# A change to a kernel

A Trainium2 kernel in raw Bass. Each change is traced through the code before it is run; then its result is given, and at the end why.

## The inputs

From the reference program:

~~~python
kernel_name = 'mk_prb_d1_jaxref_r8_3d02a6'
~~~

The reference program's inputs, by name, type and shape:

~~~text
L0_attn_x: float32 [2, 2048, 128]
L0_attn_W_in: float32 [128, 512]
L0_attn_b_in: float32 [512]
L0_attn_W_x: float32 [256, 32]
L0_attn_b_x: float32 [32]
L0_attn_W_dt: float32 [256, 256]
L0_attn_b_dt: float32 [256]
L0_attn_W_out: float32 [256, 128]
L0_attn_b_out: float32 [128]
L0_attn_A_log: float32 [256, 16]
L0_attn_D_param: float32 [256]
L0_ffn_router_w: float32 [128, 8]
L0_ffn_router_b: float32 [8]
L0_ffn_routed_w1: float32 [8, 128, 64]
L0_ffn_routed_w3: float32 [8, 128, 64]
L0_ffn_routed_w2: float32 [8, 64, 128]
L0_ffn_shared_w1: float32 [2, 128, 64]
L0_ffn_shared_w3: float32 [2, 128, 64]
L0_ffn_shared_w2: float32 [2, 64, 128]
~~~

## The kernel

This version passes the check below. Parts that the changes do not touch are left out, as marked.

~~~python
import concourse.bass as bass
from concourse import mybir
from contextlib import ExitStack
F32 = mybir.dt.float32
BF16 = mybir.dt.bfloat16
U32 = mybir.dt.uint32
ALU = mybir.AluOpType
ACT = mybir.ActivationFunctionType
EXP_LN_SET = "natural_log_exp_and_others"
P = 128
BATCH, SEQ, D = 2, 2048, 128
INNER, STATES = 256, 16
KD = INNER // P
EXPERTS, SHARED, H = 8, 2, 64
EPT = P // H
RT = EXPERTS // EPT
ET = (EXPERTS + SHARED) // EPT
CHUNK = 512
NT = CHUNK // P
CHUNKS = BATCH * SEQ // CHUNK
CPB = SEQ // CHUNK
PARTS = 3
BC = 2 * STATES
SPREAD = PARTS * (BC + EXPERTS)
EPS = 1e-5
BIG = 3.4028234e38
POOL_B = [s for s in range(STATES) if s % 2 == 1]
DVE_B = [s for s in range(STATES) if s not in POOL_B]
POOL_B_LAST = [5, 11]
C_RING, Y_RING, B_RING, BX_DVE_RING, BX_POOL_RING, H_RING = 4, 4, 4, 4, 4, 8
assert len(POOL_B) % BX_POOL_RING == 0 and len(DVE_B) % BX_DVE_RING == 0
N_FIRST, N_WEIGHTS, N_SMALL = 5, 11, 4 + PARTS
ACT_STEPS, DVE_STEPS = 2 * 4, 2 * 2
SLOT = {"T0": 6, "R0": 7, "Z0": 8, "Z1": 8, "Z2": 9, "Z3": 9, "O0": 10, "A0": 10, "X0": 11, "D0": 12, "O1": 12,
        "D1": 13, "A1": 13, "O2": 14, "O3": 14, "A2": 15, "A3": 16, "A4": 17, "M0": 19, "M1": 19,
        "G0": 20, "M2": 20, "G1": 21, "G2": 21, "M3": 21, "G3": 22, "M4": 22}
JOBS = list(SLOT)
JOB_BANKS = 3
while len(JOBS) % JOB_BANKS:
    JOBS.append("--")
BANK = {job: i % JOB_BANKS for i, job in enumerate(JOBS)}
LOAD_B, SPREAD_B, BX, DECAY, SCAN, LOAD_C, TIMES_C, SUM = 1, 0, -1, -3, -4, -4, -6, -8
STATS, RSTD, NORM, FINISH_Y, TOP2, DIFF, RATIO, TOTAL, GATES, SILU_XZ = 2, 2, 4, 7, 8, 8, 9, 10, 10, 10
SAVE_BC, REST_1, PART_2, REST_2, DTU, SILU_UP, RESIDUAL = 13, 13, 14, 15, 15, 19, 8
LOAD_X, LOAD_RESIDUAL, SEND = 6, 0, 15
class Chunk:
    def __init__(self, k, turn=None):
        self.k, self.turn, self.parity = k, turn, k % 2
    def __add__(self, d):
        return Chunk(self.k + d, self.turn)
    def count(self, per, more):
        v = per * self.k + more
        return v if self.turn is None else self.turn * (2 * per) + v
    @property
    def index(self):
        return self.count(1, 0)
    def since(self, k):
        return self.turn is not None or self.k >= k
    @property
    def pool_b(self):
        return POOL_B_LAST if self.turn is None and self.k == CHUNKS - 1 else POOL_B
    @property
    def dve_b(self):
        return [s for s in range(STATES) if s not in self.pool_b]
    @property
    def first(self):
        return self.turn is None and self.k == 0
    @property
    def real(self):
        return self.turn is not None or 0 <= self.k < CHUNKS
class Steps:
    def __init__(self):
        self.n, self.turn, self.per = 0, None, 0
    def next(self):
        self.n += 1
        return self.n if self.turn is None else self.turn * self.per + self.n
    def enter(self, turn, per):
        self.turn, self.per, self.base = turn, per, self.n
    def leave(self, turns):
        assert self.n - self.base == self.per, (self.n - self.base, self.per)
        self.n, self.turn = self.base + turns * self.per, None
def job_before(n, job):
    i = JOBS.index(job) - JOB_BANKS
    while True:
        m = n if i >= 0 else n + -1
        before = JOBS[i % len(JOBS)]
        if before == "--" or not job_lives(m, before):
            i -= JOB_BANKS
            if m.turn is None and m.k < 0:
                return None
            if i < -len(JOBS):
                return None
            continue
        return m, before
def job_lives(n, job):
    return n.turn is not None or (0 <= n.k - 2 < CHUNKS if job[0] == "O" else n.real)
def at_state(c, slot, ahead):
    return c + (slot + ahead) // STATES, (slot + ahead) % STATES
def mixed_layer_program(nc, x, W_in, b_in, W_x, b_x, W_dt, b_dt, W_out, b_out, A_log, D_param,
                        router_w, router_b, routed_w1, routed_w3, routed_w2,
# ... lines 101 to 104 left out
    with ctx:
        def sb(name, shape, dt=F32):
            return ctx.enter_context(nc.sbuf_tensor(name, shape, dt))
        def pb(name, shape):
            return ctx.enter_context(nc.psum_tensor(name, shape, F32))
        def sem(name):
            return ctx.enter_context(nc.semaphore(name))
        w_in = sb("w_in", [P, 2 * INNER])
        w_x3 = sb("w_x3", [P, KD, PARTS * BC])
# ... lines 114 to 116 left out
        w1 = sb("w1", [P, EXPERTS + SHARED, H])
# ... lines 118 to 121 left out
        bias_dt = sb("bias_dt", [P, KD])
# ... lines 123 to 125 left out
        a_log = sb("a_log", [P, KD, STATES])
        a_neg = sb("a_neg", [P, KD, STATES])
        ident = sb("ident", [P, P])
        selector = sb("selector", [SPREAD, STATES + RT, P], BF16)
# ... lines 130 to 157 left out
        xz = sb("xz", [P, 2, 2 * KD, CHUNK])
# ... lines 159 to 165 left out
        dtu = sb("dtu", [P, 2, KD, CHUNK])
# ... lines 167 to 169 left out
        h_ring = sb("h_ring", [P, KD, H_RING, CHUNK])
        bx_dve = sb("bx_dve", [P, BX_DVE_RING, KD, CHUNK])
        bx_pool = sb("bx_pool", [P, BX_POOL_RING, KD, CHUNK])
        b_sb = sb("b_sb", [P, B_RING, CHUNK])
# ... lines 174 to 176 left out
        decay_ps = pb("decay_ps", [P, KD, CHUNK])
        b_ps = pb("b_ps", [P, CHUNK])
# ... lines 179 to 181 left out
        s_weights = sem("weights_loaded")
        s_small = sem("small_loaded")
        s_selector = sem("selector_made")
# ... lines 185 to 211 left out
        s_silu = sem("silu_done")
# ... lines 213 to 218 left out
        s_parts = sem("parts_ready")
# ... lines 220 to 222 left out
        s_dt = sem("dt_ready")
        s_dtu = sem("dtu_ready")
# ... lines 225 to 227 left out
        s_Bps = sem("b_spread")
        s_Gps = sem("gate_spread")
        s_saved = sem("bc_saved")
        s_Bsb = [sem(f"b_loaded_{i}") for i in range(B_RING)]
# ... lines 232 to 247 left out
        block = ctx.enter_context(nc.Block())
        def whole_run(eng, main, steps=None, per=0, first=1, last=CHUNKS - 2):
            chunks = [Chunk(k) for k in range(-1, CHUNKS + 1)]
            pairs = (last - first + 1) // 2
# ... lines 252 to 263 left out
        def _(sp):
            def load_x(c):
                if c.since(2):
                    sp.wait_ge(s_xn, c.count(1, -1))
                sp.dma_start(x_t[:, c.parity], x_v[c.index]).then_inc(s_x[c.parity], 16)
            def load_residual(c):
                if c.since(1):
                    sp.wait_ge(s_sent, c.count(16, 0))
                sp.dma_start(x_res[:], x_v[c.index]).then_inc(s_res, 16)
            def send(c):
                sp.wait_ge(s_out, c.count(NT, NT))
                sp.dma_start(out_v[c.index], out_sb[:]).then_inc(s_sent, 16)
            def save_bc(n):
                sp.wait_ge(s_xdbl, n.count(1, 1))
                sp.dma_start(bc_rows[n.parity], rest[0:BC, :]).then_inc(s_saved, 16)
            def load_b(c, s):
                k = c.pool_b.index(s)
                if k == 0 and c.turn is None:
                    sp.wait_ge(s_saved, c.count(16, 16))
                if k >= B_RING or c.since(1):
                    sp.wait_ge(s_bxp, c.count(len(POOL_B), k + 1 - B_RING))
                sp.dma_start(b_sb[:, k % B_RING], bc_rows[c.parity, s:s + 1, :].to_broadcast([P, CHUNK])
                             ).then_inc(s_Bsb[k % B_RING], 16)
            def load_c(c, s):
                if s >= C_RING or c.since(1):
                    sp.wait_ge(s_hc, c.count(STATES, s + 1 - C_RING))
                sp.dma_start(c_sb[:, s % C_RING],
                             bc_rows[c.parity, STATES + s:STATES + s + 1, :].to_broadcast([P, CHUNK])
                             ).then_inc(s_Csb[s % C_RING], 16)
            def main(c):
                n = c + 1
                for slot in range(STATES):
                    if slot == SEND and (c + -1).real:
                        send(c + -1)
                    d, s = at_state(c, slot, LOAD_B)
                    if d.real and s in d.pool_b:
                        load_b(d, s)
                    d, s = at_state(c, slot, LOAD_C)
                    if d.real:
                        load_c(d, s)
                    if slot == SAVE_BC and n.real:
                        save_bc(n)
                    if slot == LOAD_X and (n + 1).real and (n + 1).since(2):
                        load_x(n + 1)
                    if slot == LOAD_RESIDUAL and (c + -1).real:
                        load_residual(c + -1)
            load_x(Chunk(0))
            sp.dma_start(ident[:], ident_c).then_inc(s_ident, 16)
            for dst, src in [
                (w_r[:], router_w), (w_in[:], W_in), (iota[:], iota_c),
                (w1[:, 0:EXPERTS, :], routed_w1.rearrange("e d h -> d e h")),
                (w1[:, EXPERTS:, :], shared_w1.rearrange("e d h -> d e h")),
            ]:
                sp.dma_start(dst, src).then_inc(s_first, 16)
            for dst, src in [
                (rows[:], rows_c), (part_mask[:], part_mask_c),
                (w_dt[:], W_dt.rearrange("(k p) n -> p k n", p=P)),
                (w3[:, 0:EXPERTS, :], routed_w3.rearrange("e d h -> d e h")),
                (w3[:, EXPERTS:, :], shared_w3.rearrange("e d h -> d e h")),
                (keep[:], keep_c), (d_par[:], D_param),
                (bias_out[:], b_out.rearrange("(a d) -> a d", a=1).to_broadcast([P, D])),
                (w_out[:], W_out.rearrange("(k p) n -> p k n", p=P)),
                (w2[:, 0:RT, :], routed_w2.rearrange("(j e) h d -> (e h) j d", e=EPT)),
                (w2[:, RT, :], shared_w2.rearrange("e h d -> (e h) d")),
            ]:
                sp.dma_start(dst, src).then_inc(s_weights, 16)
            load_x(Chunk(1))
            whole_run(sp, main, first=2, last=CHUNKS - 3)
            sp.wait_ge(s_sent, 16 * CHUNKS)
            sp.wait_ge(s_saved, 16 * CHUNKS)
        @block.gpsimd
        def _(pool):
            def inverse_deviation(n):
                pool.wait_ge(s_stats, n.count(1, 1))
                pool.tensor_tensor(minus_mean[:], mean_var[:, :, 0], minus_one[:], ALU.mult)
                pool.tensor_tensor(var_eps[:], mean_var[:, :, 1], eps[:], ALU.add).then_inc(s_vareps, 1)
                pool.wait_ge(s_vareps, n.count(1, 1))
                pool.tensor_tensor(rstd[:], var_eps[:], minus_half[:], ALU.pow).then_inc(s_rstd, 1)
                pool.wait_ge(s_rstd, n.count(1, 1))
                pool.tensor_tensor(shift[:], minus_mean[:], rstd[:], ALU.mult).then_inc(s_shift, 1)
            def wide(ap):
                return ap.unsqueeze(3).to_broadcast([P, NT, 2, EXPERTS])
            def second_less_first(n):
                pool.wait_ge(s_top, n.count(1, 1))
                pool.tensor_tensor(diff[:], top[:, :, 1], top[:, :, 0], ALU.subtract).then_inc(s_diff, 1)
                pool.tensor_copy(top_f[:], top_at[:, :, 0:2]).then_inc(s_diff, 1)
            def gates(n):
                pool.wait_ge(s_gate1, n.count(1, 1))
                pool.tensor_tensor(gate[:, :, 1], ratio[:], gate[:, :, 0], ALU.mult).then_inc(s_gate2, 1)
                pool.wait_ge(s_gate2, n.count(1, 1))
                pool.tensor_tensor(pick[:], pick[:], wide(gate[:]), ALU.mult).then_inc(s_pick, 1)
                pool.wait_ge(s_pick, n.count(1, 1))
                for q in range(PARTS):
                    ins = pool.tensor_tensor(gates3[:, :, q], pick[:, :, 0], pick[:, :, 1], ALU.add)
                ins.then_inc(s_gates, 1)
            def make_selectors():
                pool.wait_ge(s_weights, 16 * N_WEIGHTS)
                pool.tensor_copy(selector[:, 0:STATES], rows[:, 0:STATES].unsqueeze(2).to_broadcast([SPREAD, STATES, P])
                                 ).then_inc(s_selector, 1)
                pool.tensor_copy(selector[:, STATES:].rearrange("r j (e h) -> r (j e) h", e=EPT),
                                 rows[:, STATES:].unsqueeze(2).to_broadcast([SPREAD, EXPERTS, H])).then_inc(s_selector, 1)
            def dt_times_u(n):
                pool.wait_ge(s_dt, n.count(KD, KD))
                pool.tensor_tensor(dtu[:, n.parity], dt[:, n.parity], xz[:, n.parity, 0:KD],
                                   ALU.mult).then_inc(s_dtu, 1)
            def residual_plus_bias(c):
                pool.wait_ge(s_res, c.count(16, 16))
                pool.tensor_tensor(x_res[:], x_res[:], bias_out[:].unsqueeze(1).to_broadcast([P, NT, D]),
                                   ALU.add).then_inc(s_resid, 1)
            def bx(c, s):
                k = c.pool_b.index(s)
                if k == 0:
                    pool.wait_ge(s_dtu, c.count(1, 1))
                loads = len(POOL_B) // B_RING
                pool.wait_ge(s_Bsb[k % B_RING], c.count(16 * loads, 16 * (k // B_RING + 1)))
                before = (c.pool_b if k >= BX_POOL_RING else POOL_B)[k - BX_POOL_RING]
                if k >= BX_POOL_RING:
                    pool.wait_ge(s_scan, c.count(KD * STATES, KD * (before + 1)))
                elif c.since(1):
                    pool.wait_ge(s_scan, c.count(KD * STATES, KD * (before + 1 - STATES)))
                pool.tensor_tensor(bx_pool[:, k % BX_POOL_RING], dtu[:, c.parity],
                                   b_sb[:, k % B_RING].unsqueeze(1).to_broadcast([P, KD, CHUNK]),
                                   ALU.mult).then_inc(s_bxp, 1)
            def h_times_c(c, s):
                loads = STATES // C_RING
                pool.wait_ge(s_Csb[s % C_RING], c.count(16 * loads, 16 * (s // C_RING + 1)))
                pool.wait_ge(s_scan, c.count(KD * STATES, KD * (s + 1)))
                if s >= Y_RING or c.since(1):
                    pool.wait_ge(s_sum, c.count(STATES, s + 1 - Y_RING))
                pool.tensor_tensor(hc[:, s % Y_RING], h_ring[:, :, s % H_RING],
                                   c_sb[:, s % C_RING].unsqueeze(1).to_broadcast([P, KD, CHUNK]),
                                   ALU.mult).then_inc(s_hc, 1)
            def main(c):
                for slot in range(STATES):
                    n = c + 1
                    d, s = at_state(c, slot, BX)
                    if d.real and s in d.pool_b:
                        bx(d, s)
                    if slot == RSTD and n.real:
                        inverse_deviation(n)
                        if n.first:
                            make_selectors()
                    if slot == DIFF and n.real:
                        second_less_first(n)
                    if slot == GATES and n.real:
                        gates(n)
                    if slot == DTU and n.real:
                        dt_times_u(n)
                    d, s = at_state(c, slot, TIMES_C)
                    if d.real:
                        h_times_c(d, s)
                    if slot == RESIDUAL and (c + -1).real:
                        residual_plus_bias(c + -1)
            for q in range(PARTS):
                pool.dma_start(bias_x3[q * BC:(q + 1) * BC, :], b_x.rearrange("(n a) -> n a", a=1)
                               ).then_inc(s_biasx, 16)
            pool.memset(minus_half[:], -0.5).then_inc(s_half, 1)
# ... lines 421 to 425 left out
        def _(act):
            steps = Steps()
            def normalise(n):
                act.wait_ge(s_shift, n.count(1, 1))
                for t in range(NT):
                    ins = nc.scalar.activation(xn[:, t], x_t[:, n.parity, t], ACT.Identity,
                                               scale=rstd[:, t:t + 1], bias=shift[:, t:t + 1])
                ins.then_inc(s_xn, 1)
            def transposed_rows(n):
                act.wait_ge(s_T, n.count(1, 1))
                nc.scalar.copy(xn_t[:], job_ps[BANK["T0"]][:]).then_inc(s_xnT, 1)
            def decay_rates():
                act.wait_ge(s_small, 16 * N_SMALL)
                nc.scalar.activation(a_neg[:], a_log[:], ACT.Exp).then_inc(s_a, 1)
                act.wait_ge(s_a, 1)
                nc.scalar.activation(a_neg[:], a_neg[:], ACT.Copy, scale=-1.0).then_inc(s_a, 1)
            def input_projection(n, m):
                if m == 0 and n.since(2):
                    act.wait_ge(s_yz, n.count(1, -1))
                if m == 0 and n.first:
                    decay_rates()
                act.wait_ge(s_Z, n.count(2 * KD, m + 1))
                nc.scalar.activation(xz[:, n.parity, m], job_ps[BANK[f"Z{m}"]][:], ACT.Identity,
                                     bias=bias_in[:, m:m + 1]).then_inc(s_xz, 1)
            def expert_up(n, j):
                act.wait_ge(s_A, n.count(ET, j + 1))
                nc.scalar.copy(up[:, j], job_ps[BANK[f"A{j}"]][:]).then_inc(s_up, 1)
            def first_part(n):
                if n.first:
                    act.wait_ge(s_biasx, 16 * PARTS)
                    act.wait_ge(s_nobias, 1)
                act.wait_ge(s_X, n.count(1, 1))
                nc.scalar.activation(rest[:], job_ps[BANK["X0"]][0:SPREAD, :], ACT.Identity,
                                     bias=bias_x3[:, 0:1]).then_inc(s_xdbl, 1)
                act.wait_ge(s_xdbl, n.count(1, 1))
                nc.scalar.copy(part[:], rest[:]).then_inc(s_p1, 1)
            def second_part(n):
                act.wait_ge(s_r1, n.count(1, 1))
                nc.scalar.copy(part[:], rest[:]).then_inc(s_p2, 1)
            def softplus_begin(n, k):
                ps = job_ps[BANK[f"D{k}"]]
                act.wait_ge(s_D, n.count(KD, k + 1))
                nc.scalar.activation(soft[:, k], ps[:], ACT.Abs, bias=bias_dt[:, k:k + 1]).then_inc(s_act, 1)
                nc.scalar.activation(dt[:, n.parity, k], ps[:], ACT.Relu, bias=bias_dt[:, k:k + 1]).then_inc(s_relu, 1)
            def softplus_end(n, k):
                act.wait_ge(s_act, steps.next())
                nc.scalar.activation(soft[:, k], soft[:, k], ACT.Exp, scale=-1.0).then_inc(s_act, 1)
                act.wait_ge(s_act, steps.next())
                nc.scalar.activation(soft[:, k], soft[:, k], ACT.Ln, bias=1.0).then_inc(s_soft, 1)
            def silu_xz(n):
                act.wait_ge(s_xz, n.count(2 * KD, 2 * KD))
                nc.scalar.activation(xz[:, n.parity], xz[:, n.parity], ACT.Silu).then_inc(s_silu, 1)
                nc.scalar.preload_act_table_set(EXP_LN_SET)
            def silu_up(n):
                act.wait_ge(s_up, n.count(ET, ET))
                nc.scalar.activation(up[:], up[:], ACT.Silu).then_inc(s_upsilu, 1)
                nc.scalar.preload_act_table_set(EXP_LN_SET)
            def gate_ratio(n):
                act.wait_ge(s_diff, n.count(2, 2))
                nc.scalar.activation(ratio[:], diff[:], ACT.Exp).then_inc(s_ratio, 1)
                act.wait_ge(s_ratio, n.count(1, 1))
                nc.scalar.activation(total[:], ratio[:], ACT.Identity, bias=1.0).then_inc(s_total, 1)
            def decay(c, s):
                if s == 0 and c.first:
                    act.wait_ge(s_a, 2)
                for k in range(KD):
                    if s == 0:
                        act.wait_ge(s_dt, c.count(KD, k + 1))
                    if s > 0 or c.since(1):
                        act.wait_ge(s_scan, c.count(KD * STATES, KD * (s - 1) + k + 1))
                    nc.scalar.activation(decay_ps[:, k], dt[:, c.parity, k], ACT.Exp,
                                         scale=a_neg[:, k, s:s + 1]).then_inc(s_decay, 1)
            def evacuate(n, slot):
                for job in JOBS:
                    k = int(job[1]) if job in SLOT else None
                    if SLOT.get(job) != slot - 1:
                        continue
                    if job[0] == "T":
                        transposed_rows(n)
                    if job[0] == "Z":
                        input_projection(n, k)
                    if job[0] == "A":
                        expert_up(n, k)
                    if job[0] == "X":
                        first_part(n)
                    if job[0] == "D":
                        softplus_begin(n, k)
                        softplus_end(n, k)
            def main(c):
                n = c + 1
                for slot in range(STATES):
                    d, s = at_state(c, slot, DECAY)
                    if d.real:
                        decay(d, s)
                    if c.real:
                        evacuate(c, slot + STATES)
                        if slot + STATES == SILU_UP:
                            silu_up(c)
                    if n.real:
                        evacuate(n, slot)
                        if slot == NORM:
                            normalise(n)
                        if slot == RATIO:
                            gate_ratio(n)
                        if slot == PART_2:
                            second_part(n)
                        if slot == SILU_XZ:
                            silu_xz(n)
            small = [
                (bias_in[:], b_in),
                (bias_r[:], router_b.rearrange("(a d) -> a d", a=1).to_broadcast([P, EXPERTS])),
            ]
            small += [(w_x3[:, :, q * BC:(q + 1) * BC], W_x.rearrange("(k p) n -> p k n", p=P)) for q in range(PARTS)]
            small += [(bias_dt[:], b_dt), (a_log[:], A_log.rearrange("(k p) s -> p k s", p=P))]
            assert len(small) == N_SMALL
            for dst, src in small:
                act.dma_start(dst, src).then_inc(s_small, 16)
            nc.scalar.preload_act_table_set(EXP_LN_SET)
            whole_run(act, main, steps, ACT_STEPS)
        @block.vector
        def _(dve):
            V = nc.vector
            steps = Steps()
            def every_tile(ap):
                return ap.unsqueeze(1).to_broadcast([P, NT, EXPERTS])
            def norm_stats(n):
                loaded = 16 * (n.k // 2 + 1)
                dve.wait_ge(s_x[n.parity], loaded if n.turn is None else n.turn * 16 + loaded)
                for t in range(NT):
                    ins = V.bn_stats(stats[:, t], x_t[:, n.parity, t])
                ins.then_inc(s_dve, 1)
                dve.wait_ge(s_dve, steps.next())
                V.memset(seat[:], 0.0)
                for t in range(NT):
                    ins = V.bn_aggr(mean_var[:, t], stats[:, t])
                ins.then_inc(s_stats, 1)
            def route_top(n):
                if n.first:
                    dve.wait_ge(s_small, 16 * N_SMALL)
                    dve.wait_ge(s_first, 16 * N_FIRST)
                dve.wait_ge(s_R, n.count(1, 1))
                V.tensor_tensor(logits[:], job_ps[BANK["R0"]][:, 0:NT * EXPERTS].rearrange("p (t e) -> p t e", t=NT),
# ... lines 568 to 578 left out
            def first_gate(n):
                dve.wait_ge(s_total, n.count(1, 1))
                V.tensor_tensor(pick[:], iota[:].unsqueeze(1).unsqueeze(1).to_broadcast([P, NT, 2, EXPERTS]),
                                top_f[:].unsqueeze(3).to_broadcast([P, NT, 2, EXPERTS]), ALU.is_equal)
                V.reciprocal(gate[:, :, 0], total[:]).then_inc(s_gate1, 1)
            def take_part_1(n):
                if n.first:
                    dve.wait_ge(s_weights, 16 * N_WEIGHTS)
                dve.wait_ge(s_saved, n.count(16, 16))
                dve.wait_ge(s_p1, n.count(1, 1))
                V.scalar_tensor_tensor(rest[:], part[:], part_mask[:, 0:1], rest[:], ALU.mult, ALU.add).then_inc(s_r1, 1)
            def take_part_2(n):
                dve.wait_ge(s_p2, n.count(1, 1))
                V.scalar_tensor_tensor(parts[:, n.parity], part[:], part_mask[:, 1:2], rest[:],
                                       ALU.mult, ALU.add).then_inc(s_parts, 1)
            def softplus_sum(n, k):
                dve.wait_ge(s_soft, n.count(KD, k + 1))
                V.tensor_tensor(dt[:, n.parity, k], dt[:, n.parity, k], soft[:, k], ALU.add).then_inc(s_dt, 1)
            def hidden(n, j):
                if j == 0:
                    dve.wait_ge(s_upsilu, n.count(1, 1))
                dve.wait_ge(s_M, n.count(ET, j + 1))
                V.tensor_tensor(hid[:, n.parity, j], job_ps[BANK[f"M{j}"]][:], up[:, j], ALU.mult).then_inc(s_hid, 1)
            def gated(n, j):
                dve.wait_ge(s_Gps, n.count(RT, j + 1))
                dve.wait_ge(s_hid, n.count(ET, j + 1))
                V.tensor_tensor(hid[:, n.parity, j], job_ps[BANK[f"G{j}"]][:], hid[:, n.parity, j],
                                ALU.mult).then_inc(s_gated, 1)
            def bx(c, s):
                k = c.dve_b.index(s)
                if k == 0:
                    dve.wait_ge(s_dtu, c.count(1, 1))
                dve.wait_ge(s_Bps, c.count(len(DVE_B), k + 1))
                before = (c.dve_b if k >= BX_DVE_RING else DVE_B)[k - BX_DVE_RING]
                if k >= BX_DVE_RING:
                    dve.wait_ge(s_scan, c.count(KD * STATES, KD * (before + 1)))
                elif c.since(1):
                    dve.wait_ge(s_scan, c.count(KD * STATES, KD * (before + 1 - STATES)))
                V.tensor_tensor(bx_dve[:, k % BX_DVE_RING], b_ps[:].unsqueeze(1).to_broadcast([P, KD, CHUNK]),
                                dtu[:, c.parity], ALU.mult).then_inc(s_bxd, 1)
            def scan(c, s):
                if s in c.pool_b:
                    k, src, ring = c.pool_b.index(s), bx_pool, BX_POOL_RING
                    dve.wait_ge(s_bxp, c.count(len(POOL_B), k + 1))
                else:
                    k, src, ring = c.dve_b.index(s), bx_dve, BX_DVE_RING
                    dve.wait_ge(s_bxd, c.count(len(DVE_B), k + 1))
                if s % H_RING == 0:
                    extra = 0 if c.turn is None and c.k == CHUNKS - 1 else s // H_RING
                    dve.wait_ge(s_carry, c.count(STATES // H_RING, 1 + extra))
                if s >= H_RING or c.since(1):
                    dve.wait_ge(s_hc, c.count(STATES, s + 1 - H_RING))
                for d in range(KD):
                    dve.wait_ge(s_decay, c.count(KD * STATES, KD * s + d + 1))
                    V.tensor_tensor_scan(h_ring[:, d, s % H_RING], decay_ps[:, d], src[:, k % ring, d],
                                         carry[:, d, s:s + 1], ALU.mult, ALU.add).then_inc(s_scan, 1)
            def keep_carry(c, s):
                dve.wait_ge(s_scan, c.count(KD * STATES, KD * (s + 1)))
                following = (c + 1).index
                V.tensor_scalar(carry[:, :, s + 1 - H_RING:s + 1], h_ring[:, :, :, CHUNK - 1],
                                keep[:, 0, bass.ds(following, 1)], keep[:, 1, bass.ds(following, 1)],
                                ALU.max, ALU.min).then_inc(s_carry, 1)
            def finish_y(c):
                dve.wait_ge(s_sum, c.count(STATES, STATES))
                for k in range(KD):
                    V.scalar_tensor_tensor(y_ps[:, k], xz[:, c.parity, k], d_par[:, k:k + 1], y_ps[:, k],
                                           ALU.mult, ALU.add).then_inc(s_skip, 1)
                dve.wait_ge(s_skip, c.count(KD, KD))
                V.tensor_tensor(yz[:], y_ps[:], xz[:, c.parity, KD:], ALU.mult).then_inc(s_yz, 1)
            def add_residual(c, t):
                dve.wait_ge(s_O, c.count(NT, t + 1))
                if t == 0:
                    dve.wait_ge(s_resid, c.count(1, 1))
                V.tensor_tensor(out_sb[:, t], job_ps[BANK[f"O{t}"]][:, 0:D], x_res[:, t], ALU.add).then_inc(s_out, 1)
# ... lines 653 to 671 left out
            def main(c):
                n = c + 1
                for slot in range(STATES):
# ... lines 675 to 688 left out
                    for t in range(NT):
                        if slot == SLOT[f"O{t}"] + 1 and (c + -1).real:
                            add_residual(c + -1, t)
            V.memset(bias_x3[PARTS * BC:SPREAD, :], 0.0).then_inc(s_nobias, 1)
            V.memset(carry[:], 0.0).then_inc(s_carry, 1)
            whole_run(dve, main, steps, DVE_STEPS)
        @block.tensor
        def _(pe):
            mm = nc.tensor.matmul
            def bank_for(n, job):
                found = job_before(n, job)
                if found:
                    m, before = found
                    kind, j = before[0], int(before[1])
                    if kind == "T":
                        pe.wait_ge(s_xnT, m.count(1, 1))
                    elif kind == "R":
                        pe.wait_ge(s_logits, m.count(1, 1))
                    elif kind == "Z":
                        pe.wait_ge(s_xz, m.count(2 * KD, j + 1))
                    elif kind == "A":
                        pe.wait_ge(s_up, m.count(ET, j + 1))
                    elif kind == "O":
                        pe.wait_ge(s_out, m.count(NT, j + 1 - 2 * NT))
                    elif kind == "X":
                        pe.wait_ge(s_xdbl, m.count(1, 1))
                    elif kind == "D":
                        pe.wait_ge(s_relu, m.count(KD, j + 1))
                    elif kind == "M":
                        pe.wait_ge(s_hid, m.count(ET, j + 1))
                    elif kind == "G":
                        pe.wait_ge(s_gated, m.count(RT, j + 1))
                return job_ps[BANK[job]]
            def project_out(c, t, ps):
                if t == 0:
                    pe.wait_ge(s_gated, c.count(RT, RT))
                    pe.wait_ge(s_hid, c.count(ET, ET))
                    pe.wait_ge(s_yz, c.count(1, 1))
                tile = slice(t * P, (t + 1) * P)
                for j in range(ET):
                    mm(ps[:, 0:D], hid[:, c.parity, j, tile], w2[:, j], start=(j == 0), stop=False)
                for k in range(KD):
                    ins = mm(ps[:, 0:D], yz[:, k, tile], w_out[:, k], start=False, stop=(k == KD - 1))
                ins.then_inc(s_O, 1)
            def front_job(n, job):
                ps = bank_for(n, job)
                u = xz[:, n.parity]
                kind, j = job[0], int(job[1])
                if kind == "T" and n.first:
                    pe.wait_ge(s_ident, 16)
                if kind == "R" and n.first:
                    pe.wait_ge(s_first, 16 * N_FIRST)
                if kind == "X" and n.first:
                    pe.wait_ge(s_small, 16 * N_SMALL)
                if kind == "D" and n.first:
                    pe.wait_ge(s_weights, 16 * N_WEIGHTS)
                if kind == "G" and n.first:
                    pe.wait_ge(s_selector, 2)
                if kind == "T":
                    pe.wait_ge(s_xn, n.count(1, 1))
                    for t in range(NT):
                        ins = nc.tensor.transpose(ps[:, t * P:(t + 1) * P], xn[:, t], ident[:])
                    ins.then_inc(s_T, 1)
                if kind == "R":
                    pe.wait_ge(s_xnT, n.count(1, 1))
                    for t in range(NT):
                        ins = mm(ps[:, t * EXPERTS:(t + 1) * EXPERTS], xn_t[:, t * P:(t + 1) * P], w_r[:],
                                 start=True, stop=True)
                    ins.then_inc(s_R, 1)
                if kind == "Z":
                    mm(ps[:], w_in[:, j * P:(j + 1) * P], xn_t[:], start=True, stop=True).then_inc(s_Z, 1)
                if kind == "A":
                    mm(ps[:], w1[:, EPT * j:EPT * (j + 1)], xn_t[:], start=True, stop=True).then_inc(s_A, 1)
                if kind == "O":
                    project_out(n + -2, j, ps)
                if kind == "X":
                    pe.wait_ge(s_silu, n.count(1, 1))
                    pe.wait_ge(s_gates, n.count(1, 1))
                    for k in range(KD):
                        mm(ps[0:PARTS * BC, :], w_x3[:, k], u[:, k], start=(k == 0), stop=(k == KD - 1))
                    for t in range(NT):
                        ins = mm(ps[PARTS * BC:SPREAD, t * P:(t + 1) * P],
                                 gates3[:, t].rearrange("p q e -> p (q e)"), ident[:], start=True, stop=True)
                    ins.then_inc(s_X, 1)
                if kind == "D":
                    for k in range(KD):
                        ins = mm(ps[:], w_dt[:, k, j * P:(j + 1) * P], u[:, k], start=(k == 0), stop=(k == KD - 1))
                    ins.then_inc(s_D, 1)
                if kind == "M":
                    mm(ps[:], w3[:, EPT * j:EPT * (j + 1)], xn_t[:], start=True, stop=True).then_inc(s_M, 1)
                if kind == "G":
                    pe.wait_ge(s_parts, n.count(1, 1))
                    mm(ps[:], selector[:, STATES + j], parts[:, n.parity], start=True, stop=True).then_inc(s_Gps, 1)
            def spread_b(c, s):
                k = c.dve_b.index(s)
                if k == 0:
                    pe.wait_ge(s_parts, c.count(1, 1))
                if k > 0 or c.since(1):
                    pe.wait_ge(s_bxd, c.count(len(DVE_B), k))
                mm(b_ps[:], selector[:, s], parts[:, c.parity], start=True, stop=True).then_inc(s_Bps, 1)
            def sum_states(c, s):
                pe.wait_ge(s_hc, c.count(STATES, s + 1))
                if s == 0 and c.since(1):
                    pe.wait_ge(s_yz, c.count(1, 0))
                for d in range(KD):
                    ins = mm(y_ps[:, d], ident[:], hc[:, s % Y_RING, d], start=(s == 0), stop=(s == STATES - 1))
                ins.then_inc(s_sum, 1)
            def jobs(n, slot):
                for job in JOBS:
                    if SLOT.get(job) == slot and job_lives(n, job):
                        front_job(n, job)
            def main(c):
                for slot in range(STATES):
                    d, s = at_state(c, slot, SUM)
                    if d.real and s > 0:
                        sum_states(d, s)
                    e, i = at_state(c, slot, SPREAD_B)
                    if e.real and i in e.dve_b:
                        spread_b(e, i)
                    jobs(c, slot + STATES)
                    jobs(c + 1, slot)
                    if d.real and s == 0:
                        sum_states(d, s)
            whole_run(pe, main, first=2, last=CHUNKS - 3)
_INS = ["L0_attn_x", "L0_attn_W_in", "L0_attn_b_in", "L0_attn_W_x", "L0_attn_b_x", "L0_attn_W_dt", "L0_attn_b_dt",
# ... lines 814 to 816 left out
def _constants(np):
# ... lines 818 to 831 left out
    iota = np.tile(np.arange(EXPERTS, dtype=np.float32), (P, 1))
    return [("ident", np.eye(P, dtype=np.float32)), ("rows", rows), ("part_mask", mask), ("iota", iota),
            ("keep", keep)]
def kernel(**inputs):
# ... lines 836 to 843 left out
    for name, a in list(data.items()) + _constants(_np):
        a = _np.ascontiguousarray(a)
        arrays[f"in_{name}_dram"] = a
        args.append(nc.dram_tensor(f"in_{name}_dram", a.shape, mybir.dt.from_np(a.dtype), kind="ExternalInput").ap())
    args.append(nc.dram_tensor("bc_rows", (2, BC, CHUNK), F32, kind="Internal").ap())
    args.append(nc.dram_tensor("out_dram", (BATCH, SEQ, D), F32, kind="ExternalOutput").ap())
# ... lines 850 to 853 left out
~~~

## The check

Each version is built for the chip and then run in the instruction-level simulator with its race detector on. The run must end, and the outputs must be finite and agree with the reference within bounds. A version can fail by a data race, a semaphore race, a deadlock, NaN or inf, wrong values, a read of memory that it has not written, or a refusal by the build. The simulator fills memory that was never written with NaN and refuses most reads of bytes that still belong to an earlier tile.

## Change 1, to the kernel above

~~~diff
--- before.py
+++ after.py
@@ -24,12 +24,13 @@
 SPREAD = PARTS * (BC + EXPERTS)
 EPS = 1e-5
 BIG = 3.4028234e38
-POOL_B = [s for s in range(STATES) if s % 2 == 1]
+POOL_B = [1, 3, 5, 7, 10, 12, 14]
 DVE_B = [s for s in range(STATES) if s not in POOL_B]
 POOL_B_LAST = [5, 11]
-C_RING, Y_RING, B_RING, BX_DVE_RING, BX_POOL_RING, H_RING = 4, 4, 4, 4, 4, 8
-assert len(POOL_B) % BX_POOL_RING == 0 and len(DVE_B) % BX_DVE_RING == 0
-N_FIRST, N_WEIGHTS, N_SMALL = 5, 11, 4 + PARTS
+C_RING, Y_RING, B_RING, BX_DVE_RING, BX_POOL_RING, H_RING = 4, 4, 2, 3, 2, 8
+assert 2 * len(POOL_B) % BX_POOL_RING == 0 and 2 * len(DVE_B) % BX_DVE_RING == 0
+assert 2 * len(POOL_B) % B_RING == 0
+N_FIRST, N_WEIGHTS, N_SMALL = 3, 13 + PARTS, 4
 ACT_STEPS, DVE_STEPS = 2 * 4, 2 * 2
 SLOT = {"T0": 6, "R0": 7, "Z0": 8, "Z1": 8, "Z2": 9, "Z3": 9, "O0": 10, "A0": 10, "X0": 11, "D0": 12, "O1": 12,
         "D1": 13, "A1": 13, "O2": 14, "O3": 14, "A2": 15, "A3": 16, "A4": 17, "M0": 19, "M1": 19,
@@ -41,7 +42,7 @@
 BANK = {job: i % JOB_BANKS for i, job in enumerate(JOBS)}
 LOAD_B, SPREAD_B, BX, DECAY, SCAN, LOAD_C, TIMES_C, SUM = 1, 0, -1, -3, -4, -4, -6, -8
 STATS, RSTD, NORM, FINISH_Y, TOP2, DIFF, RATIO, TOTAL, GATES, SILU_XZ = 2, 2, 4, 7, 8, 8, 9, 10, 10, 10
-SAVE_BC, REST_1, PART_2, REST_2, DTU, SILU_UP, RESIDUAL = 13, 13, 14, 15, 15, 19, 8
+SAVE_BC, REST_1, PART_2, REST_2, DTU, SILU_UP, RESIDUAL = 13, 13, 14, 15, (14, 15), 19, 8
 LOAD_X, LOAD_RESIDUAL, SEND = 6, 0, 15
 class Chunk:
     def __init__(self, k, turn=None):
@@ -68,6 +69,11 @@
     @property
     def real(self):
         return self.turn is not None or 0 <= self.k < CHUNKS
+def ring_slot(c, per, k, ring):
+    return (per * c.k + k) % ring
+def ring_fills(c, per, k, ring):
+    fills = (per * c.k + k) // ring + 1
+    return fills if c.turn is None else c.turn * (2 * per // ring) + fills
 class Steps:
     def __init__(self):
         self.n, self.turn, self.per = 0, None, 0
@@ -282,8 +288,9 @@
                     sp.wait_ge(s_saved, c.count(16, 16))
                 if k >= B_RING or c.since(1):
                     sp.wait_ge(s_bxp, c.count(len(POOL_B), k + 1 - B_RING))
-                sp.dma_start(b_sb[:, k % B_RING], bc_rows[c.parity, s:s + 1, :].to_broadcast([P, CHUNK])
-                             ).then_inc(s_Bsb[k % B_RING], 16)
+                i = ring_slot(c, len(POOL_B), k, B_RING)
+                sp.dma_start(b_sb[:, i], bc_rows[c.parity, s:s + 1, :].to_broadcast([P, CHUNK])
+                             ).then_inc(s_Bsb[i], 16)
             def load_c(c, s):
                 if s >= C_RING or c.since(1):
                     sp.wait_ge(s_hc, c.count(STATES, s + 1 - C_RING))
@@ -311,11 +318,12 @@
             sp.dma_start(ident[:], ident_c).then_inc(s_ident, 16)
             for dst, src in [
                 (w_r[:], router_w), (w_in[:], W_in), (iota[:], iota_c),
-                (w1[:, 0:EXPERTS, :], routed_w1.rearrange("e d h -> d e h")),
-                (w1[:, EXPERTS:, :], shared_w1.rearrange("e d h -> d e h")),
             ]:
                 sp.dma_start(dst, src).then_inc(s_first, 16)
             for dst, src in [
+                (w1[:, 0:EXPERTS, :], routed_w1.rearrange("e d h -> d e h")),
+                (w1[:, EXPERTS:, :], shared_w1.rearrange("e d h -> d e h")),
+                *[(w_x3[:, :, q * BC:(q + 1) * BC], W_x.rearrange("(k p) n -> p k n", p=P)) for q in range(PARTS)],
                 (rows[:], rows_c), (part_mask[:], part_mask_c),
                 (w_dt[:], W_dt.rearrange("(k p) n -> p k n", p=P)),
                 (w3[:, 0:EXPERTS, :], routed_w3.rearrange("e d h -> d e h")),
@@ -362,9 +370,9 @@
                                  ).then_inc(s_selector, 1)
                 pool.tensor_copy(selector[:, STATES:].rearrange("r j (e h) -> r (j e) h", e=EPT),
                                  rows[:, STATES:].unsqueeze(2).to_broadcast([SPREAD, EXPERTS, H])).then_inc(s_selector, 1)
-            def dt_times_u(n):
-                pool.wait_ge(s_dt, n.count(KD, KD))
-                pool.tensor_tensor(dtu[:, n.parity], dt[:, n.parity], xz[:, n.parity, 0:KD],
+            def dt_times_u(n, k):
+                pool.wait_ge(s_dt, n.count(KD, k + 1))
+                pool.tensor_tensor(dtu[:, n.parity, k], dt[:, n.parity, k], xz[:, n.parity, k],
                                    ALU.mult).then_inc(s_dtu, 1)
             def residual_plus_bias(c):
                 pool.wait_ge(s_res, c.count(16, 16))
@@ -373,16 +381,16 @@
             def bx(c, s):
                 k = c.pool_b.index(s)
                 if k == 0:
-                    pool.wait_ge(s_dtu, c.count(1, 1))
-                loads = len(POOL_B) // B_RING
-                pool.wait_ge(s_Bsb[k % B_RING], c.count(16 * loads, 16 * (k // B_RING + 1)))
+                    pool.wait_ge(s_dtu, c.count(KD, KD))
+                i, loads = ring_slot(c, len(POOL_B), k, B_RING), ring_fills(c, len(POOL_B), k, B_RING)
+                pool.wait_ge(s_Bsb[i], loads * 16)
                 before = (c.pool_b if k >= BX_POOL_RING else POOL_B)[k - BX_POOL_RING]
                 if k >= BX_POOL_RING:
                     pool.wait_ge(s_scan, c.count(KD * STATES, KD * (before + 1)))
                 elif c.since(1):
                     pool.wait_ge(s_scan, c.count(KD * STATES, KD * (before + 1 - STATES)))
-                pool.tensor_tensor(bx_pool[:, k % BX_POOL_RING], dtu[:, c.parity],
-                                   b_sb[:, k % B_RING].unsqueeze(1).to_broadcast([P, KD, CHUNK]),
+                pool.tensor_tensor(bx_pool[:, ring_slot(c, len(POOL_B), k, BX_POOL_RING)], dtu[:, c.parity],
+                                   b_sb[:, i].unsqueeze(1).to_broadcast([P, KD, CHUNK]),
                                    ALU.mult).then_inc(s_bxp, 1)
             def h_times_c(c, s):
                 loads = STATES // C_RING
@@ -401,14 +409,14 @@
                         bx(d, s)
                     if slot == RSTD and n.real:
                         inverse_deviation(n)
-                        if n.first:
-                            make_selectors()
                     if slot == DIFF and n.real:
                         second_less_first(n)
                     if slot == GATES and n.real:
                         gates(n)
-                    if slot == DTU and n.real:
-                        dt_times_u(n)
+                        if n.first:
+                            make_selectors()
+                    if slot in DTU and n.real:
+                        dt_times_u(n, DTU.index(slot))
                     d, s = at_state(c, slot, TIMES_C)
                     if d.real:
                         h_times_c(d, s)
@@ -474,7 +482,9 @@
                 nc.scalar.activation(soft[:, k], soft[:, k], ACT.Ln, bias=1.0).then_inc(s_soft, 1)
             def silu_xz(n):
                 act.wait_ge(s_xz, n.count(2 * KD, 2 * KD))
-                nc.scalar.activation(xz[:, n.parity], xz[:, n.parity], ACT.Silu).then_inc(s_silu, 1)
+                u, z = xz[:, n.parity, 0:KD], xz[:, n.parity, KD:]
+                nc.scalar.activation(u, u, ACT.Silu).then_inc(s_silu, 1)
+                nc.scalar.activation(z, z, ACT.Silu).then_inc(s_silu, 1)
                 nc.scalar.preload_act_table_set(EXP_LN_SET)
             def silu_up(n):
                 act.wait_ge(s_up, n.count(ET, ET))
@@ -521,22 +531,21 @@
                         evacuate(c, slot + STATES)
                         if slot + STATES == SILU_UP:
                             silu_up(c)
+                    if n.real and slot == PART_2:
+                        second_part(n)
                     if n.real:
                         evacuate(n, slot)
                         if slot == NORM:
                             normalise(n)
                         if slot == RATIO:
                             gate_ratio(n)
-                        if slot == PART_2:
-                            second_part(n)
                         if slot == SILU_XZ:
                             silu_xz(n)
             small = [
                 (bias_in[:], b_in),
                 (bias_r[:], router_b.rearrange("(a d) -> a d", a=1).to_broadcast([P, EXPERTS])),
+                (bias_dt[:], b_dt), (a_log[:], A_log.rearrange("(k p) s -> p k s", p=P)),
             ]
-            small += [(w_x3[:, :, q * BC:(q + 1) * BC], W_x.rearrange("(k p) n -> p k n", p=P)) for q in range(PARTS)]
-            small += [(bias_dt[:], b_dt), (a_log[:], A_log.rearrange("(k p) s -> p k s", p=P))]
             assert len(small) == N_SMALL
             for dst, src in small:
                 act.dma_start(dst, src).then_inc(s_small, 16)
@@ -607,21 +616,23 @@
             def bx(c, s):
                 k = c.dve_b.index(s)
                 if k == 0:
-                    dve.wait_ge(s_dtu, c.count(1, 1))
+                    dve.wait_ge(s_dtu, c.count(KD, KD))
                 dve.wait_ge(s_Bps, c.count(len(DVE_B), k + 1))
                 before = (c.dve_b if k >= BX_DVE_RING else DVE_B)[k - BX_DVE_RING]
                 if k >= BX_DVE_RING:
                     dve.wait_ge(s_scan, c.count(KD * STATES, KD * (before + 1)))
                 elif c.since(1):
                     dve.wait_ge(s_scan, c.count(KD * STATES, KD * (before + 1 - STATES)))
-                V.tensor_tensor(bx_dve[:, k % BX_DVE_RING], b_ps[:].unsqueeze(1).to_broadcast([P, KD, CHUNK]),
+                V.tensor_tensor(bx_dve[:, ring_slot(c, len(DVE_B), k, BX_DVE_RING)], b_ps[:].unsqueeze(1).to_broadcast([P, KD, CHUNK]),
                                 dtu[:, c.parity], ALU.mult).then_inc(s_bxd, 1)
             def scan(c, s):
                 if s in c.pool_b:
-                    k, src, ring = c.pool_b.index(s), bx_pool, BX_POOL_RING
+                    k = c.pool_b.index(s)
+                    bx_s = bx_pool[:, ring_slot(c, len(POOL_B), k, BX_POOL_RING)]
                     dve.wait_ge(s_bxp, c.count(len(POOL_B), k + 1))
                 else:
-                    k, src, ring = c.dve_b.index(s), bx_dve, BX_DVE_RING
+                    k = c.dve_b.index(s)
+                    bx_s = bx_dve[:, ring_slot(c, len(DVE_B), k, BX_DVE_RING)]
                     dve.wait_ge(s_bxd, c.count(len(DVE_B), k + 1))
                 if s % H_RING == 0:
                     extra = 0 if c.turn is None and c.k == CHUNKS - 1 else s // H_RING
@@ -630,7 +641,7 @@
                     dve.wait_ge(s_hc, c.count(STATES, s + 1 - H_RING))
                 for d in range(KD):
                     dve.wait_ge(s_decay, c.count(KD * STATES, KD * s + d + 1))
-                    V.tensor_tensor_scan(h_ring[:, d, s % H_RING], decay_ps[:, d], src[:, k % ring, d],
+                    V.tensor_tensor_scan(h_ring[:, d, s % H_RING], decay_ps[:, d], bx_s[:, d],
                                          carry[:, d, s:s + 1], ALU.mult, ALU.add).then_inc(s_scan, 1)
             def keep_carry(c, s):
                 dve.wait_ge(s_scan, c.count(KD * STATES, KD * (s + 1)))
@@ -738,12 +749,8 @@
                     pe.wait_ge(s_ident, 16)
                 if kind == "R" and n.first:
                     pe.wait_ge(s_first, 16 * N_FIRST)
-                if kind == "X" and n.first:
-                    pe.wait_ge(s_small, 16 * N_SMALL)
-                if kind == "D" and n.first:
+                if kind == "A" and j == 0 and n.first:
                     pe.wait_ge(s_weights, 16 * N_WEIGHTS)
-                if kind == "G" and n.first:
-                    pe.wait_ge(s_selector, 2)
                 if kind == "T":
                     pe.wait_ge(s_xn, n.count(1, 1))
                     for t in range(NT):
@@ -762,7 +769,7 @@
                 if kind == "O":
                     project_out(n + -2, j, ps)
                 if kind == "X":
-                    pe.wait_ge(s_silu, n.count(1, 1))
+                    pe.wait_ge(s_silu, n.count(2, 1))
                     pe.wait_ge(s_gates, n.count(1, 1))
                     for k in range(KD):
                         mm(ps[0:PARTS * BC, :], w_x3[:, k], u[:, k], start=(k == 0), stop=(k == KD - 1))
@@ -781,6 +788,8 @@
                     mm(ps[:], selector[:, STATES + j], parts[:, n.parity], start=True, stop=True).then_inc(s_Gps, 1)
             def spread_b(c, s):
                 k = c.dve_b.index(s)
+                if k == 0 and c.first:
+                    pe.wait_ge(s_selector, 2)
                 if k == 0:
                     pe.wait_ge(s_parts, c.count(1, 1))
                 if k > 0 or c.since(1):
~~~

### Trace

1. The hunks, in order.
 - Constants: `POOL_B` gets 7 states, so `DVE_B` gets 9. Rings: `B_RING` 2, `BX_DVE_RING` 3, `BX_POOL_RING` 2. Load counts become 3, 16 and 4. `DTU` becomes `(14, 15)`.
 - New helpers: `ring_slot`, `ring_fills`.
 - SP: `load_b` uses `b_sb[:, i]` and `s_Bsb[i]`; the `w1` and `w_x3` loads move to `s_weights`.
 - Pool: `dt_times_u` is split per k, `bx` is reindexed, `make_selectors` moves to slot 10.
 - ACT: `silu_xz` is split, `second_part` moves ahead of `evacuate`, the small list is shorter.
 - DVE: `bx` and `scan` use the new slots.
 - PE: the first-use waits on `s_small`, `s_weights`, `s_selector` move; `s_silu` is counted two per chunk.

2. Load counts. `s_first` carries `w_r`, `w_in`, `iota`: 3. `s_weights` carries two `w1`, three `w_x3` and the 11 old loads: 16 = 13 + 3. `small` has `bias_in`, `bias_r`, `bias_dt`, `a_log`: 4. Each wait is for the full total, which the Trainium skill's DMA page requires, since partial values of a shared semaphore say nothing about which DMA landed.

3. Which PE reads lost a wait? `X` reads `w_x3`, now under `s_weights`. A0 waits `16 * N_WEIGHTS` = 256 at slot 10, and X0 is at slot 11 of the same PE stream. D (12, 13), M (19 on) and O for chunk 0 come later still. A0 itself reads `w1` after that wait. `Z` needs only `w_in`, covered by R0's wait of 48. ACT's `bias_dt` at D0 follows `decay_rates` at Z0, which waits 64. No weight read is exposed.

4. Does G still wait for `selector`? `if k == 0 and c.first: pe.wait_ge(s_selector, 2)` runs in `spread_b` for state 0, which is in `DVE_B`, at slot 0 of `main(Chunk(0))`. G0 of chunk 0 is at slot 20, hence slot 4 of the same call. Pool makes the selectors after `gates` at slot 10 of chunk -1; `X` needs only `s_gates`, posted before. SP issues all weight loads before the loop without waits, so no cycle arises.

5. Ring slots over the chunks. The pool position is 7c+k, the DVE position 9c+k. A turn advances two chunks, 14 or 18 positions; 14 % 2 = 0 and 18 % 3 = 0, so the static slot holds for every turn. Chunk 0, k = 0: slot 0, fill 1. Chunk 1, k = 0: position 7, slot 1, fill 4; positions 1, 3, 5, 7 are indeed four loads of slot 1. A turn adds 14 // 2 = 7 fills to each slot. Last chunk: positions 49 and 50, slots 1 and 0, fills 25 and 26, following on.

6. Reuse of `b_sb`. Load p waits `s_bxp` for 7c+k-1, which means positions up to p-2 are done; p-2 is the previous user of the slot. For the last chunk, k = 0, the value is 48, covering position 47. Each slot has at most one load in flight, so `s_Bsb[i]` is not shared by two.

7. Reuse of `bx_pool`. For k = 0 `before` is `POOL_B[-2]` = 12, for k = 1 it is 14, both of the previous chunk: positions p-2. For k = 2 it is state 1. Could it stall? `bx(5)` sits at Pool slot 6 and needs scan(1) at DVE slot 5; the smallest gap between p-2 and p is 4 states, so the wait looks back one slot. `load_b` of 5 at SP slot 4 needs bx(1) at Pool slot 2. This closes without a cycle.

8. Reuse of `bx_dve` in ordinary chunks. `DVE_B` = 0, 2, 4, 6, 8, 9, 11, 13, 15. The distance to the state three positions earlier is 5 or 6 (4 to 9, 11 to 16). A `bx` at slot s+1 follows a scan at slot s-5+4 = s-1. DVE issues that scan two slots earlier.

9. The last chunk is tighter. Its `dve_b` leaves out only 5 and 11: 0, 1, 2, 3, 4, 6, and so on. For k = 3, s = 3, `before` = 0: `bx(3)` at slot 4 waits for scan(0), also at slot 4 on the same engine. For k = 2, s = 2, `before` = `DVE_B[-1]` = 15 of chunk 6: `bx(2)` at slot 3, scan(15) at slot 19 - 16 = 3. With ring 4 the nearest was one slot earlier. If DVE's `main` issued `bx` before `scan` in a slot, DVE would wait on itself for ever; with `scan` first the wait is met. The deciding lines of DVE's `main` are left out; the printed lines give no order.

10. With `scan` first, is there a cross-engine ring? scan(0) of chunk 7 needs decay(0) (ACT slot 3), `s_carry` from scan(7) of chunk 6, `s_hc` of state 8 of chunk 6 (Pool slot 14). decay(0) needs scan(15), DVE slot 3. `spread_b(4)` at PE slot 4 waits for `bx(3)`, DVE slot 4, whose `spread_b(3)` was issued at PE slot 3. All lead backwards.

11. The split silu. `s_silu` reaches 2n+1 after u and 2n+2 after z; the Trainium skill's TensorE page calls ACT strict FIFO, so `n.count(2, 1)` is met by u. X reads only u. Who orders z before `finish_y`? DVE has waited on `s_decay` of chunk c, posted by later ACT instructions in that queue than z. `dt_times_u` reads u: X's wait, then D, `s_D`, `s_soft`, `s_dt` order it.

12. `dt_times_u` per k. The waits `count(KD, k + 1)` match one `s_dt` per k; both `bx` functions wait `count(KD, KD)`. Overwriting parity n needs chunk n-2's readers finished: by slot 14 Pool has waited on all scans of that chunk through `h_times_c`, and those scans follow every `bx`. Pool at slot 14 needs only DVE softplus for D0; the DVE scans then need `hc` from Pool slots 8 or 9, already issued.

13. `second_part` earlier. It waits `s_r1`, from DVE slot 13, which needs `s_p1`, from X0's evacuation at ACT slot 12, and `s_saved`, from SP's `save_bc` at slot 13, which waits for the `s_xdbl` of that evacuation. D1's softplus, now behind it, is not needed for `s_r1` by any printed line. `part` is overwritten only after `take_part_1` read it, through `s_r1`.

14. Weighing. Counts, slots and moved waits agree. The riskiest new access is `bx_dve` in three slots; `dve.wait_ge(s_scan, c.count(KD * STATES, KD * (before + 1)))` keeps it free of races, but makes it depend on DVE issuing `scan` ahead of `bx` in the last chunk. The forecast is a pass, with a deadlock as the one serious alternative.

Verdict before the run: it passes the check (chance of passing: 70 in 100).

### Result

The version passed the check.

## Why change 1 passed

A near version failed with a data race:

~~~text
RaceCondition: Single-core race (core 0)
READ(selector) without proper synchronization with prior op WRITE(selector) which is Pool instruction #23, but this READ is only synchronized with Pool instructions through #22.
Prior Instruction I-550 :  PL TensorCopy wait:S[weights_loaded]>=256 out=[dt.bfloat16@selector_set:[[2560, 120], [1, 2048]]] in=[dt.float32@rows_set:[[24, 120], [1, 16], [0, 128]]]  update:S[selector_made]++1
[cut]
~~~

From that version to this one:

~~~diff
--- before.py
+++ after.py
@@ -752,6 +752,4 @@
                 if kind == "A" and j == 0 and n.first:
                     pe.wait_ge(s_weights, 16 * N_WEIGHTS)
-                if kind == "G" and n.first:
-                    pe.wait_ge(s_selector, 2)
                 if kind == "T":
                     pe.wait_ge(s_xn, n.count(1, 1))
@@ -791,4 +789,6 @@
             def spread_b(c, s):
                 k = c.dve_b.index(s)
+                if k == 0 and c.first:
+                    pe.wait_ge(s_selector, 2)
                 if k == 0:
                     pe.wait_ge(s_parts, c.count(1, 1))
~~~

The easiest place to break was the first read of `selector`. Code rule: the first reader on each other engine must be behind a wait that covers the compute writer's completion, directly or through a chain, by the writer's own semaphore or that of a later compute instruction or drain in its queue. `spread_b` reads `selector[:, s]` for state 0 at slot 0 of chunk 0's pass, before G0 at slot 4 of it. In the kernel before the change, `make_selectors()` stood ahead of `gates(n)` in Pool's order, so the chain from `s_gates` through X, `s_xdbl` and `s_parts` also covered the selector writes. The change puts `make_selectors()` after `gates(n)`, and that chain no longer reaches them.

What holds now is `if k == 0 and c.first: pe.wait_ge(s_selector, 2)` in `spread_b`, ahead of the matmul. G jobs follow on the same PE queue.

The near version had that wait only under `kind == "G"`. Its message reports the write as "Pool instruction #23", a TensorCopy to `selector`, with the READ synchronised "only ... through #22". The reader is not named, but the write's `[1, 2048]` is the 16 times 128 elements of `selector[:, 0:STATES]`, which in the printed code only `spread_b` reads, first for state 0; G reads `selector[:, STATES + j]`. The printed `S[weights_loaded]>=256` also agrees with 16 loads. On a chip the near version's read could see unfinished selector bytes (not run).

The trace in hindsight. The forecast was right. Step 4 decided it: it found the `spread_b` wait and placed it ahead of G0. It asked only about G, and did not say that `spread_b` itself is the first reader or that moving `make_selectors` past `gates` ended the old cover. Step 10 is wrong in one detail: scan(0) of chunk 7 waits `s_carry` for 2 * 7 + 1 = 15, which is one from the memset and two per chunk for chunks 0 to 6, so it needs the `keep_carry` after scan(15) of chunk 6, not only the one after scan(7). That call is in left-out lines, and the pass shows that it comes in time, so the step's conclusion stands. Step 1 says that the PE wait on `s_small` moves; the diff drops it, because `w_x3` is now under `s_weights`. The recounted values hold: fills 25 and 26, 48 for the last chunk's first load, gaps of 5 or 6 on DVE in ordinary chunks and at least 4 on Pool. Steps 9, 10 and 14 rested on DVE's left-out order of `scan` and `bx`; the pass settles that no deadlock arises there in the simulator. Step 14 ranked `bx_dve` as the riskiest access; the evidence shown points to `selector`.

To carry over. When a one-time producer is moved later in its queue, list every reader of its output, find the earliest on each engine, and check that a semaphore covering the new position is waited on before that read.
